# Filler matmuls on the tensor engine ahead of batch 0's score-maximum units

A Trainium2 kernel in raw Bass, reviewed for correctness before it was run.

## The reference

~~~python
import numpy as np
import jax
import jax.numpy as jnp
def _softmax(x, axis=-1):
    return jax.nn.softmax(x, axis=axis)
def _gelu(x):
    return jax.nn.gelu(x, approximate=True)
def _silu(x):
    return jax.nn.silu(x)
def _sigmoid(x):
    return jax.nn.sigmoid(x)
def _layernorm(x, axis=-1, eps=1e-05):
    m = jnp.mean(x, axis=axis, keepdims=True)
    v = jnp.var(x, axis=axis, keepdims=True)
    return (x - m) / jnp.sqrt(v + eps)
def _scatter_add(tgt, idx, src, axis=0):
    return tgt.at[idx].add(src)
def _segment_sum(src, seg, n):
    return jax.ops.segment_sum(src, seg, n)
kernel_name = 'mk_flamingo_gated_d1_seqx_r4_16dc65'
def setup_inputs(seed: int=0):
    np.random.seed(seed)
    _w = jnp.asarray
    def _rec_inputs():
        import jax
        import jax.numpy as jnp
        _rk = jax.random.key(seed)
        x = 7.22e-05 + 1 * jax.random.normal(jax.random.fold_in(_rk, 1), (8, 256, 512), jnp.float32)
        _lenS = 256 - jax.random.randint(jax.random.fold_in(_rk, 7), (8,), 0, max(1, 256 // 4) + 1, jnp.int32)
        _lenS2 = 256 - jax.random.randint(jax.random.fold_in(_rk, 8), (8,), 0, max(1, 256 // 4) + 1, jnp.int32)
        _ctx_2048P = jax.random.normal(jax.random.fold_in(_rk, 11), (8, 16, 512), jnp.float32)
        _ctx_2048c = jax.random.dirichlet(jax.random.fold_in(_rk, 511), 0.3 * jnp.ones((16,), jnp.float32), (8, 256))
        _ctx_2048t = jnp.einsum('bsk,bkd->bsd', _ctx_2048c, _ctx_2048P)
        _ctx_2048t = _ctx_2048t * jax.lax.rsqrt(jnp.mean(jnp.square(_ctx_2048t)) + 1e-12) * 0.953939
        ctx_2048 = 4.13588e-05 + 0.999923 * (_ctx_2048t + 0.3 * jax.random.normal(jax.random.fold_in(_rk, 611), (8, 256, 512), jnp.float32))
        _validS = jnp.arange(256)[None, :] < _lenS[:, None]
        _validS2 = jnp.arange(256)[None, :] < _lenS2[:, None]
        _causal = jnp.tril(jnp.ones((256, 256), dtype=bool))
        mask_SxS2_bc0 = jnp.logical_not(jnp.broadcast_to(_validS2[0:1, :], (256, 256)))
        mask_BxS2_bk0 = jnp.logical_not(jnp.broadcast_to(_validS2[:, :], (8, 256)))
        _g = jax.random.normal(jax.random.fold_in(_rk, 9001), (2, 1), jnp.float32)
        _g = jnp.sign(_g) * jnp.maximum(jnp.abs(_g), 1.0) + (_g == 0) * 1.0
        g_xattn = _g[0]
        g_ffn = _g[1]
        return (x, ctx_2048, mask_SxS2_bc0, mask_BxS2_bk0, g_xattn, g_ffn)
    x, ctx_2048, mask_SxS2_bc0, mask_BxS2_bk0, g_xattn, g_ffn = _rec_inputs()
    def _L0_xattn_setup():
        import jax, jax.numpy as jnp
        import numpy as np
        B, LQ, LKV = (4, 256, 256)
        HID, H, G = (512, 32, 8)
        HD = HID // H
        HPG = H // G
        key = jax.random.key(seed)
        ks = jax.random.split(key, 10)
        s = 0.02
        inp = {'X': jax.random.normal(ks[0], (B, LQ, HID), jnp.float32), 'encoder_output': jax.random.normal(ks[1], (B, LKV, HID), jnp.float32), 'causal_mask': jnp.triu(jnp.ones((LQ, LKV), bool), 1), 'padding_mask': jnp.zeros((B, LKV), bool).at[B // 2:, LKV - LKV // 4:].set(True), 'Wq': jax.random.normal(ks[2], (HID, HID), jnp.float32) * s, 'bq': jnp.zeros((HID,), jnp.float32), 'Wk': jax.random.normal(ks[3], (G * HD, HID), jnp.float32) * s, 'bk': jnp.zeros((G * HD,), jnp.float32), 'Wv': jax.random.normal(ks[4], (G * HD, HID), jnp.float32) * s, 'bv': jnp.zeros((G * HD,), jnp.float32), 'Wo': jax.random.normal(ks[5], (HID, HID), jnp.float32) * s, 'bo': jnp.zeros((HID,), jnp.float32)}
        return inp
    _L0_xattn_all = _L0_xattn_setup()
    _L0_xattn_in = {k: v for k, v in _L0_xattn_all.items() if k in ('Wq', 'bq', 'Wk', 'bk', 'Wv', 'bv', 'Wo', 'bo')}
    del _L0_xattn_all
    def _L0_ffn_setup():
        import jax, jax.numpy as jnp
        import numpy as np
        B, S, H, I = (1, 64, 512, 1536)
        def _quantized_matmul(x, w, scale):
            wq = w.astype(jnp.float8_e4m3fn).astype(x.dtype)
            y = jnp.einsum('bsi,io->bso', x, wq)
            return y * scale
        key = jax.random.key(seed)
        ks = jax.random.split(key, 7)
        return {'x': jax.random.normal(ks[0], (B, S, H), dtype=jnp.float32), 'gate_w': jax.random.normal(ks[1], (H, I), dtype=jnp.float32) * 0.02, 'up_w': jax.random.normal(ks[2], (H, I), dtype=jnp.float32) * 0.02, 'down_w': jax.random.normal(ks[3], (I, H), dtype=jnp.float32) * 0.02, 'gate_scale': jax.random.uniform(ks[4], (I,), dtype=jnp.float32, minval=0.5, maxval=1.5), 'up_scale': jax.random.uniform(ks[5], (I,), dtype=jnp.float32, minval=0.5, maxval=1.5), 'down_scale': jax.random.uniform(ks[6], (H,), dtype=jnp.float32, minval=0.5, maxval=1.5)}
    _L0_ffn_all = _L0_ffn_setup()
    _L0_ffn_in = {k: v for k, v in _L0_ffn_all.items() if k in ('gate_w', 'up_w', 'down_w', 'gate_scale', 'up_scale', 'down_scale')}
    del _L0_ffn_all
    return {'x': x, 'ctx_2048': ctx_2048, 'mask_SxS2_bc0': mask_SxS2_bc0, 'mask_BxS2_bk0': mask_BxS2_bk0, 'g_xattn': g_xattn, 'g_ffn': g_ffn, 'L0_xattn_Wq': _L0_xattn_in['Wq'], 'L0_xattn_bq': _L0_xattn_in['bq'], 'L0_xattn_Wk': _L0_xattn_in['Wk'], 'L0_xattn_bk': _L0_xattn_in['bk'], 'L0_xattn_Wv': _L0_xattn_in['Wv'], 'L0_xattn_bv': _L0_xattn_in['bv'], 'L0_xattn_Wo': _L0_xattn_in['Wo'], 'L0_xattn_bo': _L0_xattn_in['bo'], 'L0_ffn_gate_w': _L0_ffn_in['gate_w'], 'L0_ffn_up_w': _L0_ffn_in['up_w'], 'L0_ffn_down_w': _L0_ffn_in['down_w'], 'L0_ffn_gate_scale': _L0_ffn_in['gate_scale'], 'L0_ffn_up_scale': _L0_ffn_in['up_scale'], 'L0_ffn_down_scale': _L0_ffn_in['down_scale']}
def reference(x, ctx_2048, mask_SxS2_bc0, mask_BxS2_bk0, g_xattn, g_ffn, L0_xattn_Wq, L0_xattn_bq, L0_xattn_Wk, L0_xattn_bk, L0_xattn_Wv, L0_xattn_bv, L0_xattn_Wo, L0_xattn_bo, L0_ffn_gate_w, L0_ffn_up_w, L0_ffn_down_w, L0_ffn_gate_scale, L0_ffn_up_scale, L0_ffn_down_scale):
    import jax
    import jax.numpy as jnp
    def _L0_xattn_ref(X, encoder_output, causal_mask, padding_mask, Wq, bq, Wk, bk, Wv, bv, Wo, bo):
        import jax, jax.numpy as jnp
        import numpy as np
        B, LQ, LKV = (4, 256, 256)
        HID, H, G = (512, 32, 8)
        HD = HID // H
        HPG = H // G
        b = X.shape[0]
        q = X @ Wq.T + bq
        k = encoder_output @ Wk.T + bk
        v = encoder_output @ Wv.T + bv
        q = q.reshape(b, LQ, G, HPG, HD).transpose(0, 2, 3, 1, 4)
        k = k.reshape(b, LKV, G, HD).transpose(0, 2, 1, 3)
        v = v.reshape(b, LKV, G, HD).transpose(0, 2, 1, 3)
        scores = jnp.einsum('bgrqd,bgkd->bgrqk', q, k) / jnp.sqrt(jnp.float32(HD))
        scores = jnp.where(causal_mask[None, None, None, :, :], -jnp.inf, scores)
        scores = jnp.where(padding_mask[:, None, None, None, :], -jnp.inf, scores)
        w = jax.nn.softmax(scores, axis=-1)
        out = jnp.einsum('bgrqk,bgkd->bgrqd', w, v)
        out = out.reshape(b, H, LQ, HD).transpose(0, 2, 1, 3).reshape(b, LQ, HID)
        return out @ Wo.T + bo
    def _L0_ffn_ref(x, gate_w, up_w, down_w, gate_scale, up_scale, down_scale):
        import jax, jax.numpy as jnp
        import numpy as np
        B, S, H, I = (1, 64, 512, 1536)
        def _quantized_matmul(x, w, scale):
            wq = w.astype(jnp.float8_e4m3fn).astype(x.dtype)
            y = jnp.einsum('bsi,io->bso', x, wq)
            return y * scale
        gate = jax.nn.silu(_quantized_matmul(x, gate_w, gate_scale))
        up = _quantized_matmul(x, up_w, up_scale)
        fuse = gate * up
        return _quantized_matmul(fuse, down_w, down_scale)
    x = x + jnp.tanh(g_xattn[0]) * _L0_xattn_ref(_layernorm(x, axis=-1), ctx_2048, mask_SxS2_bc0, mask_BxS2_bk0, L0_xattn_Wq, L0_xattn_bq, L0_xattn_Wk, L0_xattn_bk, L0_xattn_Wv, L0_xattn_bv, L0_xattn_Wo, L0_xattn_bo)
    x = x + jnp.tanh(g_ffn[0]) * _L0_ffn_ref(_layernorm(x, axis=-1), L0_ffn_gate_w, L0_ffn_up_w, L0_ffn_down_w, L0_ffn_gate_scale, L0_ffn_up_scale, L0_ffn_down_scale)
    return x
_drawn_inputs = setup_inputs
def setup_inputs(seed=0):
    import zlib
    import numpy as np
    out = dict(_drawn_inputs(seed))
    spreads = {'L0_xattn_bq': (0.0, 0.8),
     'L0_xattn_bk': (0.0, 0.8),
     'L0_xattn_bv': (0.0, 0.1),
     'L0_xattn_bo': (0.0, 0.1)}
    factors = {'L0_xattn_Wq': 8.0, 'L0_xattn_Wk': 8.0}
    for name, (base, spread) in spreads.items():
        noise = np.random.default_rng([zlib.crc32(name.encode()), seed]).standard_normal(out[name].shape)
        drawn = base * np.exp(spread * noise) if base else spread * noise
        out[name] = jnp.asarray(drawn.astype(out[name].dtype))
    for name, factor in factors.items():
        out[name] = (out[name] * factor).astype(out[name].dtype)
    return out
~~~

## The kernel before

This version passed the check below.

Parts that the change does not touch are left out, as marked.

~~~python
import concourse.bass as bass
from concourse import mybir
from contextlib import ExitStack
NB, L, D = 8, 256, 512
H, G, HD = 32, 8, 16
HPG = H // G
F = 1536
P = 128
TT = L // P
KT = D // P
FT = F // P
PAIRS = H // 2
KV = G * HD
SX = 4.0
SWQK = 16.0
SWVO = 256.0
SQK = SX * SWQK
SSC = SQK * SQK * 4.0
SM = 2048.0
SA = 64.0
SF = 64.0
BIG = 1.0e30
STEPS = 32
SUMS_AT = (1, 2)
WHEN = {
# ... lines 26 to 36 left out
ROWS_AT = ((WHEN["mrow", 1] - SUMS_AT[1]) // 4, (WHEN["mrow", 0] + STEPS - SUMS_AT[1]) // 4)
CHAINS = {
# ... lines 39 to 42 left out
A_USES, B_USES, C_USES = (len(chain) for chain in CHAINS.values())
A_HIGH = A_USES - 1
A_PLACE = {piece: n + 1 for n, piece in enumerate(CHAINS["a"])}
BANK = {
# ... lines 47 to 50 left out
SETUP = ["Wk", "columns", "Wq0", "Wq1", "Wq2", "Wq3", "Wv", "mask", "Wo0", "Wo1", "Wo2", "Wo3"]
SETUP_AT = {0: (0, 2), 9: (2, 6), 22: (6, 8), 28: (8, 12)}
GATES_AT = 24
RING = 4
# ... lines 55 to 79 left out
def xattn_ffn(nc, x, ctx, mask_qk, mask_pad, g_att, g_ffn, Wq, bq, Wk, bk, Wv, bv, Wo, bo,
              gate_w, up_w, down_w, gate_s, up_s, down_s, ident_in, spread_in, out):
    f32, f16, f8, u8 = mybir.dt.float32, mybir.dt.float16, mybir.dt.float8e4, mybir.dt.uint8
    ALU, ACT = mybir.AluOpType, mybir.ActivationFunctionType
    es = ExitStack()
    with es:
        def sb(name, shape, dt):
            return es.enter_context(nc.sbuf_tensor(name, shape, dt))
        def sem(name):
            return es.enter_context(nc.semaphore(name))
        wq_h, wq_l = sb("wq_h", [P, KT, D], f16), sb("wq_l", [P, KT, D], f16)
        wo_h, wo_l = sb("wo_h", [P, KT, D], f16), sb("wo_l", [P, KT, D], f16)
        wk_h, wk_l = sb("wk_h", [P, KT, KV], f16), sb("wk_l", [P, KT, KV], f16)
# ... lines 93 to 147 left out
        sc = [es.enter_context(nc.psum_tensor(f"sc{i}", [P, 2 * D], f32)) for i in range(2)]
        av = es.enter_context(nc.psum_tensor("av", [P, D], f32))
        work = [es.enter_context(nc.psum_tensor(f"work{i}", [P, D], f32)) for i in range(3)]
        q_dram = nc.dram_tensor("q_scratch", [2, D, L], f16, kind="Internal").ap()
        k_dram = nc.dram_tensor("k_scratch", [2, KV, L], f16, kind="Internal").ap()
# ... lines 153 to 213 left out
        def weight(name):
            if name in ("Wk", "Wv"):
                return (wk_h[:, :, :], wk_l[:, :, :], SWQK) if name == "Wk" else (wv_h[:, :, :], wv_l[:, :, :], SWVO)
            k = int(name[2])
            return (wq_h[:, k, :], wq_l[:, k, :], SWQK) if name[1] == "q" else (wo_h[:, k, :], wo_l[:, k, :], SWVO)
        block = es.enter_context(nc.Block())
        @block.sync
# ... lines 221 to 411 left out
        def _(act):
# ... lines 413 to 425 left out
            def steps(r, par):
                for step in range(STEPS):
# ... lines 428 to 437 left out
                    for name, n, b, odd in pieces(r, par, step):
# ... lines 439 to 470 left out
                        if name == "mrow":
                            act.wait_ge(mr_ready, 2 * b + n + 1)
                            past(act, mr_in, 64 * (2 * b + n))
                            act.activation(nm[:, :], av[0:H // 2, 0:L], ACT.Copy, scale=-1.0 / SM)
                            act.activation(nm_h[:, :], av[0:H // 2, 0:L], ACT.Copy,
                                           scale=-1.0 / SM).then_inc(mr_high, 1)
                        if name == "split_att":
# ... lines 478 to 507 left out
            def sums(b, g):
                act.wait_ge(av_ready, 8 * b + g + 1)
                past(act, att_in[g // 4], 128 * b)
                past(act, den_in, 64 * b)
                act.activation(un[:, g, :], av[:, 0:L], ACT.Copy).then_inc(un_ready, 1)
            iterations(act, steps)
        @block.vector
# ... lines 515 to 520 left out
                dve.wait_ge(tanh_g, 1)
                dve.tensor_scalar(tgbo[:, :], tgbo[:, :], tg[:, 0:1], None, ALU.mult)
                dve.tensor_scalar(tgo[:, :], tg[:, 0:1], 1.0 / (SWVO * SA), None, ALU.mult)
                dve.tensor_scalar(dsb[:, :], dsb[:, :], tg[:, 1:2], 1.0 / SF, ALU.mult,
                                  ALU.mult).then_inc(gates_ready, 1)
            def set_up(first, behind):
                for n in range(first, behind):
                    bank = sc[n % 4 // 2][:, D * (n % 2):D * (n % 2) + D]
                    if SETUP[n] == "mask":
                        dve.wait_ge(set_ready, n + 1)
                        dve.tensor_scalar(mask_k[:, :, :], bank.rearrange("p (t l) -> p t l", t=TT), -BIG, None,
                                          ALU.mult).then_inc(set_free, 1)
                        dve.tensor_scalar(mask_q[:, :, :], mask_f[:, :, :], -BIG, None, ALU.mult).then_inc(masks_f, 1)
                    elif SETUP[n] == "columns":
                        dve.wait_ge(set_ready, n + 1)
                        dve.tensor_scalar(padc_all[:, :], bank[:, 0:row_bq], -BIG, None, ALU.mult)
                        dve.tensor_scalar(bq_c[:, :], bank[:, row_bq:row_bk], SQK, None, ALU.mult)
                        dve.tensor_scalar(bk_c[:, :], bank[:, row_bk:row_gs], SQK, None, ALU.mult)
                        dve.tensor_scalar(tanh_s[:, :], bank[:, row_gs:row_us], 0.5 / SX, None, ALU.mult)
                        dve.tensor_scalar(gs_c[:, :], bank[:, row_gs:row_us], 0.5 * SF / (SX * SX), None,
                                          ALU.mult).then_inc(columns_ready, 1)
                        dve.wait_ge(columns_ready, 1)
                        dve.tensor_tensor(fuse_s[:, :], bank[:, row_us:row_us + FT], gs_c[:, :],
                                          ALU.mult).then_inc(set_free, 1)
                    else:
                        w_h, w_l, scale = weight(SETUP[n])
                        dve.wait_ge(set_high, sum(name[0] == "W" for name in SETUP[:n + 1]))
                        dve.scalar_tensor_tensor(out=w_l, in0=bank, scalar=scale, in1=w_h, op0=ALU.mult,
                                                 op1=ALU.subtract).then_inc(set_free, 1)
            dve.wait_ge(ld_cols, 80)
            dve.tensor_copy(rows_in[0:NB * TT, :], padc_u8[:, :]).then_inc(rows_f, 1)
            def tile_stats(which, b, t, src):
                dve.bn_stats(bst[which][:, t, :], src[:, t, :]).then_inc(stats[which], 1)
            def piece(name, n, b, odd):
                bank = bank_of(name, n)
                if name == "stats1":
                    past(dve, ld_x, 16 * (b + 1))
                    for t in range(TT):
                        tile_stats(0, b, t, xin)
                    variance(0, b)
                if name in ("shift1", "shift2"):
                    i = int(name[-1]) - 1
                    dve.wait_ge(rstd[i], b + 1)
                    dve.scalar_tensor_tensor(out=nb_[i][:, :], in0=mv[i][:, :, 0], scalar=-1.0, in1=rs[i][:, :],
                                             op0=ALU.mult, op1=ALU.mult).then_inc(shift[i], 1)
                if name == "xT":
                    dve.wait_ge(a_high, A_HIGH * b + A_PLACE[name, n])
                    dve.tensor_tensor(xl[:, 2 * n:2 * n + 2, :], halves(bank),
                                      xh[:, 2 * n:2 * n + 2, :], ALU.subtract).then_inc(a_free, 1)
                if name == "q":
                    dve.wait_ge(a_high, A_HIGH * b + A_PLACE[name, n])
                    for i in range(2):
                        k = 2 * n + i
                        last = dve.scalar_tensor_tensor(out=ql[:, k, :], in0=bank[:, L * i:L * (i + 1)],
                                                        scalar=bq_c[:, k:k + 1], in1=qh[:, k, :], op0=ALU.add,
                                                        op1=ALU.subtract)
                    last.then_inc(a_free, 1)
                if name == "cT":
                    dve.wait_ge(a_high, A_HIGH * b + A_PLACE[name, n])
                    dve.scalar_tensor_tensor(out=cl[:, 2 * n:2 * n + 2, :], in0=halves(bank),
                                             scalar=SX, in1=ch[:, 2 * n:2 * n + 2, :], op0=ALU.mult,
                                             op1=ALU.subtract).then_inc(a_free, 1)
                if name == "k":
                    dve.wait_ge(a_high, A_HIGH * b + A_PLACE[name, n])
                    dve.scalar_tensor_tensor(out=kl[:, :], in0=bank[:, 0:L], scalar=bk_c[:, :],
                                             in1=kh[:, :], op0=ALU.add, op1=ALU.subtract).then_inc(a_free, 1)
                if name == "v":
                    dve.wait_ge(a_ready, A_USES * b + A_PLACE[name, n])
                    if isinstance(b, int) and b < 2:
                        dve.wait_ge(consts_pool, 1)
                    past(dve, av_ready, 8 * (b - 1))
                    for t in range(TT):
                        last = dve.scalar_tensor_tensor(
                            out=va[odd][:, t, :, 0:HD],
                            in0=bank[:, KV * t:KV * (t + 1)].rearrange("p (g d) -> p g d", d=HD),
                            scalar=1.0 / (SX * SWVO), in1=bv_b[:, :].rearrange("p (g d) -> p g d", d=HD),
                            op0=ALU.mult, op1=ALU.add)
                    last.then_inc(a_free, 1)
                if name == "recip":
                    dve.wait_ge(den_in, 64 * (b + 1))
                    dve.reciprocal(rden[:, :], den[:, :]).then_inc(recip_done, 1)
                    dve.wait_ge(recip_done, b + 1)
                    past(dve, b_ready, B_USES * (b - 1) + 2)
                    dve.tensor_scalar(rd[0:H, :], rden[:, :], SA, None, ALU.mult).then_inc(rd_high, 1)
                    dve.wait_ge(rd_high, b + 1)
                    dve.scalar_tensor_tensor(out=rd[H:2 * H, :], in0=rden[:, :], scalar=SA, in1=rd[0:H, :],
                                             op0=ALU.mult, op1=ALU.subtract).then_inc(rd_ready, 1)
                if name == "spread":
                    dve.wait_ge(b_ready, B_USES * b + n + 1)
                    dve.wait_ge(att_in[n], 128 * (b + 1))
                    dve.tensor_tensor(att[:, 2 * n:2 * n + 2, :], halves(bank),
                                      att_u[:, 2 * n:2 * n + 2, :], ALU.mult).then_inc(b_free, 1)
                if name == "out":
                    dve.wait_ge(b_ready, B_USES * b + n + 3)
                    dve.wait_ge(xb_ready, b + 1)
                    past(dve, y_ready, 2 * (b - 1))
                    dve.scalar_tensor_tensor(out=x2[odd][:, n, :], in0=bank[:, :], scalar=tgo[:, :], in1=xb[:, n, :],
                                             op0=ALU.mult, op1=ALU.add).then_inc(b_free, 1)
                    dve.wait_ge(b_free, B_USES * b + n + 3)
                    tile_stats(1, b, n, x2[odd])
                    if n == 1:
                        variance(1, b)
                if name == "x2T":
                    dve.wait_ge(x2_high, 2 * b + n + 1)
                    dve.tensor_tensor(h2_l[:, 2 * n:2 * n + 2, :], halves(bank),
                                      h2_h[:, 2 * n:2 * n + 2, :], ALU.subtract).then_inc(b_free, 1)
                if name == "gu":
                    dve.wait_ge(tanh_done, FT * b + n + 1)
                    dve.wait_ge(ff_done, FT * b + n + 1)
                    dve.scalar_tensor_tensor(out=ga[:, n % RING, :], in0=th[:, n % RING, :], scalar=1.0,
                                             in1=bank[:, 0:L], op0=ALU.add,
                                             op1=ALU.mult).then_inc(c_free, 1)
                if name == "down_b":
                    dve.wait_ge(c_ready, C_USES * b + FT + n + 1)
                    dve.wait_ge(stored[n], 16 * (b + 1))
                    dve.tensor_tensor(yt[:, n, :], bank[:, :], dsb[:, :], ALU.mult).then_inc(c_free, 1)
            def variance(which, b):
                passed(stats[which], 2 * (b + 1))
                for t in range(TT):
                    last = dve.bn_aggr(mv[which][:, t, :], bst[which][:, t, :])
                last.then_inc(bnagg[which], 1)
                dve.wait_ge(bnagg[which], b + 1)
                dve.tensor_scalar(ve[which][:, :], mv[which][:, :, 1], 1e-5, 1.0 / (SX * SX), ALU.add,
                                  ALU.mult).then_inc(vareps[which], 1)
            def steps(r, par):
                for step in range(STEPS):
                    u, k = step // 4, step % 4
                    unit = m_unit(r, step)
                    if unit is not None:
                        off, g, t = unit
                        b, p_ = r + off, (par if off == 0 else 1 - par)
                        past(dve, mq_ready, 2 * (b + 1))
                        past(dve, m_free, 16 * b + 2 * g + t - 1)
                        passed(m_ready, 16 * b + 2 * g + t + 1)
                        for j in range(HPG):
                            pair, hf = 2 * g + j // 2, j % 2
                            col = 16 * (g // 4) + 8 * hf + pair % 8
                            last = dve.tensor_tensor_reduce(junk[:, HPG * t + j, :], sc[k][:, place(j)],
                                                            mq[p_][:, t, :], 1.0, -3.4e38, ALU.add, ALU.max,
                                                            mx[:, t, col:col + 1])
                        last.then_inc(m_free, 1)
                    if k > 1 and there(r, 0):
                        kt = k - 2
                        past(dve, padc_ready, r + 1)
                        dve.wait_ge(t_ready, 16 * r + 2 * u + kt + 1)
                        past(dve, av_ready, 8 * r + u - 1)
                        dve.scalar_tensor_tensor(
                            out=ws[:, 2 * (u % 2) + kt, :, :], in0=sc[kt][:, :].rearrange("p (j l) -> p j l", j=HPG),
                            scalar=padc[par][:, kt:kt + 1], in1=mask_k[:, kt:kt + 1, :].broadcast_to([P, HPG, L]),
                            op0=ALU.add, op1=ALU.add).then_inc(t_free, 1)
                    late = pieces(r, par, step - 1) if step else pieces(r - 1, 1 - par, STEPS - 1)
                    for name, n, b, odd in late:
                        piece(name, n, b, odd)
                    if isinstance(r, int) and r == -2:
                        if step == 14:
                            dve.wait_ge(ld_mask, 16)
                            dve.tensor_copy(mask_f[:, :, :], mask_u8[:, :, :]).then_inc(masks_f, 1)
                            dve.wait_ge(masks_f, 1)
                        if step in SETUP_AT:
                            set_up(*SETUP_AT[step])
                        if step == GATES_AT:
                            gates()
            iterations(dve, steps)
        @block.tensor
        def _(pe):
            mm = pe.matmul
            def set_up(first, behind):
                for n in range(first, behind):
                    bank = sc[n % 4 // 2][:, D * (n % 2):D * (n % 2) + D]
                    if n >= 4:
                        pe.wait_ge(set_free, n - 3)
                    if n == 0:
                        pe.wait_ge(ld_ident, 16)
                    if SETUP[n] in ("Wq0", "Wo0"):
                        pe.wait_ge(ld_wq if SETUP[n] == "Wq0" else ld_wo, 16)
                    if SETUP[n] in ("Wk", "Wv"):
                        pe.wait_ge(ld_wk if SETUP[n] == "Wk" else ld_wv, 16)
                        st = st_k if SETUP[n] == "Wk" else st_v
                        for k in range(KT):
                            last = pe.transpose(bank[:, k * P:(k + 1) * P], st[:, k * P:(k + 1) * P], ident[:, :])
                    elif SETUP[n] == "mask":
                        pe.wait_ge(masks_f, 1)
                        for kt in range(TT):
                            for t in range(TT):
                                last = pe.transpose(bank[:, kt * L + t * P:kt * L + (t + 1) * P],
                                                    mask_f[:, t, kt * P:(kt + 1) * P], ident[:, :])
                    elif SETUP[n] == "columns":
                        pe.wait_ge(rows_f, 1)
                        rows = row_us + FT
                        last = pe.transpose(bank[:, 0:rows], rows_in[:, :], ident[0:rows, 0:rows])
                    else:
                        k = int(SETUP[n][2])
                        for t in range(KT):
                            last = pe.transpose(bank[:, t * P:(t + 1) * P], st_q[:, t, k * P:(k + 1) * P],
                                                ident[:, :])
                    last.then_inc(set_ready, 1)
            def work_bank(piece, b):
                for chain, count in bank_waits(piece, b).items():
                    past(pe, {"a": a_free, "b": b_free, "c": c_free}[chain], count)
                return work[BANK[piece]]
            def maxima(b, g, t, p_, k):
                if g == 0 and t == 0:
                    pe.wait_ge(qs_in, 96 * (b + 1))
                    pe.wait_ge(ks_in, 96 * (b + 1))
                    if isinstance(b, int) and b == 0:
                        pe.wait_ge(set_free, len(SETUP))
                past(pe, m_free, 16 * b + 2 * g - 1 + t)
                past(pe, t_free, 16 * (b - 1) + 2 * (g + 2) + t + 1 if g < 6 else 16 * b + 2 * (g - 6) + t + 1)
                for j in range(HPG):
                    pair, at = 2 * g + j // 2, 64 * (j % 2)
                    last = mm(sc[k][:, place(j)], qs[p_][at:at + 3 * HD, pair, t * P:(t + 1) * P],
                              ks[p_][at:at + 3 * HD, g, :], start=True, stop=True)
                last.then_inc(m_ready, 1)
            def scores(b, g, kt, p_):
                if g in (0, 4) and kt == 0:
                    pe.wait_ge(mr_in, 64 * (2 * b + g // 4 + 1))
                past(pe, t_free, 16 * b + 2 * g + kt - 1)
                done = 16 * b + 2 * (g + 5) + kt + 1
                past(pe, m_free, min(done, 16 * NB) if isinstance(done, int) else done)
                for j in range(HPG):
                    pair, at = 2 * g + j // 2, 64 * (j % 2)
                    last = mm(sc[kt][:, place(j)], ks[p_][at:at + 3 * HD + 2, g, kt * P:(kt + 1) * P],
                              qs[p_][at:at + 3 * HD + 2, pair, :], start=True, stop=True)
                last.then_inc(t_ready, 1)
            def weighted(b, g, kt, p_):
                pe.wait_ge(exp_done, 16 * b + 2 * g + kt + 1)
                if kt == 0:
                    past(pe, un_ready, 8 * b + g)
                    rows = 2 * b + (1 if g < ROWS_AT[0] else 2 if g < ROWS_AT[1] else 3)
                    past(pe, mr_high, min(rows, 2 * NB) if isinstance(rows, int) else rows)
                for j in range(HPG):
                    last = mm(av[32 * j:32 * (j + 1), 0:L], va[p_][:, kt, g, :],
                              ws[:, 2 * (g % 2) + kt, 2 * (j % 2) + j // 2, :], start=kt == 0, stop=kt == TT - 1)
                if kt == TT - 1:
                    last.then_inc(av_ready, 1)
            def piece(name, n, b):
                if name == "xT":
                    if n == 0:
                        pe.wait_ge(normed[0], 2 * (b + 1))
                    bank = work_bank((name, n), b)
                    for i in range(2):
                        for t in range(TT):
                            last = pe.transpose(bank[:, L * i + P * t:L * i + P * (t + 1)],
                                                xn[:, t, (2 * n + i) * P:(2 * n + i + 1) * P], ident[:, :])
                    last.then_inc(a_ready, 1)
                if name == "q":
                    if isinstance(b, int) and b == 0 and n == 0:
                        pe.wait_ge(set_free, 6)
                    pe.wait_ge(a_free, A_USES * b + A_PLACE["xT", 1])
                    bank = work_bank((name, n), b)
                    for i in range(2):
                        cols = slice((2 * n + i) * P, (2 * n + i + 1) * P)
                        for k in range(KT):
                            for s, (w, d) in enumerate(three(wq_h, wq_l, xh, xl)):
                                last = mm(bank[:, L * i:L * (i + 1)], w[:, k, cols], d[:, k, :],
                                          start=k == 0 and s == 0, stop=k == KT - 1 and s == 2)
                    last.then_inc(a_ready, 1)
                if name == "cT":
                    if n == 0:
                        pe.wait_ge(ld_c, 16 * (b + 1))
                    bank = work_bank((name, n), b)
                    for i in range(2):
                        for t in range(TT):
                            last = pe.transpose(bank[:, L * i + P * t:L * i + P * (t + 1)],
                                                cin[:, t, (2 * n + i) * P:(2 * n + i + 1) * P], ident[:, :])
                    last.then_inc(a_ready, 1)
                if name == "k":
                    if isinstance(b, int) and b == 0:
                        pe.wait_ge(set_free, 1)
                    pe.wait_ge(a_free, A_USES * b + A_PLACE["cT", 1])
                    bank = work_bank((name, n), b)
                    for k in range(KT):
                        for s, (w, d) in enumerate(three(wk_h, wk_l, ch, cl)):
                            last = mm(bank[:, 0:L], w[:, k, :], d[:, k, :], start=k == 0 and s == 0,
                                      stop=k == KT - 1 and s == 2)
                    last.then_inc(a_ready, 1)
                if name == "v":
                    if isinstance(b, int) and b == 0:
                        pe.wait_ge(set_free, 7)
                    bank = work_bank((name, n), b)
                    for t in range(TT):
                        for k in range(KT):
                            for s, (w, d) in enumerate(three(wv_h, wv_l, ch, cl)):
                                last = mm(bank[:, KV * t:KV * (t + 1)], d[:, k, t * P:(t + 1) * P], w[:, k, :],
                                          start=k == 0 and s == 0, stop=k == KT - 1 and s == 2)
                    last.then_inc(a_ready, 1)
                if name == "mrow":
                    pe.wait_ge(m_free, 16 * b + 8 * (n + 1))
                    past(pe, un_ready, 8 * b + ROWS_AT[0] if n == 1 else 8 * (b - 1) + ROWS_AT[1])
                    for t in range(TT):
                        last = pe.transpose(av[0:H // 2, P * t:P * (t + 1)], mx[:, t, 16 * n:16 * (n + 1)],
                                            ident[:, :])
                    last.then_inc(mr_ready, 1)
                if name == "spread":
                    if n == 0:
                        pe.wait_ge(rd_ready, b + 1)
                    bank = work_bank((name, n), b)
                    for i in range(2):
                        last = mm(bank[:, L * i:L * (i + 1)], spread[:, 2 * n + i, :], rd[:, :], start=True,
                                  stop=True)
                    last.then_inc(b_ready, 1)
                if name == "out":
                    if n == 0:
                        pe.wait_ge(at_ready, 2 * (b + 1))
                    bank = work_bank((name, n), b)
                    for k in range(KT):
                        for s, (d, w) in enumerate(((at_h, wo_h), (at_h, wo_l), (at_l, wo_h))):
                            last = mm(bank[:, :], d[:, k, n * P:(n + 1) * P], w[:, k, :], start=k == 0 and s == 0,
                                      stop=k == KT - 1 and s == 2)
                    last.then_inc(b_ready, 1)
                if name == "x2T":
                    if n == 0:
                        pe.wait_ge(normed[1], 2 * (b + 1))
                    bank = work_bank((name, n), b)
                    for i in range(2):
                        for t in range(TT):
                            last = pe.transpose(bank[:, L * i + P * t:L * i + P * (t + 1)],
                                                x2n[:, t, (2 * n + i) * P:(2 * n + i + 1) * P], ident[:, :])
                    last.then_inc(b_ready, 1)
                if name == "gu":
                    if n == 0 and isinstance(b, int) and b == 0:
                        pe.wait_ge(f8_done, len(slabs))
                    if n == 0:
                        pe.wait_ge(b_free, B_USES * b + 6)
                    bank = work_bank((name, n), b)
                    if not isinstance(b, int):
                        pe.sem_inc(pe_passed, 1)
                    for i, w in enumerate((wg8, wu8)):
                        for k in range(KT):
                            for s, d in enumerate((h2_h, h2_l)):
                                last = mm(bank[:, L * i:L * (i + 1)], w[:, k, n * P:(n + 1) * P], d[:, k, :],
                                          start=k == 0 and s == 0, stop=k == KT - 1 and s == 1)
                    last.then_inc(c_ready, 1)
                if name in ("down_a", "down_b"):
                    half = name == "down_b"
                    bank = work[BANK["down", n]] if half else work_bank(("down", n), b)
                    if n == 0:
                        pe.wait_ge(fl_ready, RING + FT * b + (FT if half else FT // 2))
                    if not isinstance(b, int):
                        pe.sem_inc(pe_passed, 1)
                    for c in range(FT // 2 * half, FT // 2 * (half + 1)):
                        for s, d in enumerate((f_h, f_l)):
                            last = mm(bank[:, :], d[:, c, n * P:(n + 1) * P], wd8[:, c, :], start=c == 0 and s == 0,
                                      stop=c == FT - 1 and s == 1)
                    if half:
                        last.then_inc(c_ready, 1)
            def steps(r, par):
                for step in range(STEPS):
                    u, k = step // 4, step % 4
                    if isinstance(r, int) and r == -2 and step in SETUP_AT:
                        set_up(*SETUP_AT[step])
                    unit = m_unit(r, step)
                    if unit is not None:
                        off, g, t = unit
                        maxima(r + off, g, t, par if off == 0 else 1 - par, k)
                    if k > 1 and there(r, 0):
                        scores(r, u, k - 2, par)
                    if k in SUMS_AT and u == 0 and there(r, -1):
                        weighted(r - 1, 7, SUMS_AT.index(k), 1 - par)
                    if k in SUMS_AT and u > 0 and there(r, 0):
                        weighted(r, u - 1, SUMS_AT.index(k), par)
                    for name, n, b, odd in pieces(r, par, step):
                        piece(name, n, b)
            iterations(pe, steps)
_INS = ["x", "ctx_2048", "mask_SxS2_bc0", "mask_BxS2_bk0", "g_xattn", "g_ffn", "L0_xattn_Wq", "L0_xattn_bq",
        "L0_xattn_Wk", "L0_xattn_bk", "L0_xattn_Wv", "L0_xattn_bv", "L0_xattn_Wo", "L0_xattn_bo", "L0_ffn_gate_w",
        "L0_ffn_up_w", "L0_ffn_down_w", "L0_ffn_gate_scale", "L0_ffn_up_scale", "L0_ffn_down_scale"]
def kernel(**inputs):
    import numpy as np
    import concourse.bacc as bacc
    from concourse.bass_utils import run_bass_kernel_spmd
    nc = bacc.Bacc("TRN2", target_bir_lowering=False, num_devices=1)
    arrays, args = {}, []
    to = np.zeros((2, H, KT, P), np.float16)
    for g in range(G):
        for j in range(HPG):
            at = 64 * (g % 2) + HD * j
            to[:, j * G + g, g // 2, at:at + HD] = 1.0
    consts = {"ident": np.eye(P, dtype=np.float32), "spread": to.reshape(2 * H, KT, P)}
    for name in _INS + list(consts):
        a = np.ascontiguousarray(inputs[name] if name in inputs else consts[name])
        if a.dtype == np.bool_:
            a = a.view(np.uint32)
        arrays[f"in_{name}"] = a
        args.append(nc.dram_tensor(f"in_{name}", a.shape, mybir.dt.from_np(a.dtype), kind="ExternalInput").ap())
    args.append(nc.dram_tensor("out_x", (NB, L, D), mybir.dt.float32, kind="ExternalOutput").ap())
    xattn_ffn(nc, *args)
    r = run_bass_kernel_spmd(nc, [arrays], core_ids=[0])
    return r.results[0]["out_x"]
~~~

## The change

The change keeps the PE array active while the pipeline fills, so that the clock gate has released before the first real attention work. Ahead of each score-maximum unit of batch 0, `keep_busy` issues eight fp16 matmuls on the already prepared `wq_h` weights. Their results go to the upper half of the `av` PSUM bank, columns `L:2 * L`, which nothing reads. No semaphores are added, and later batches keep their schedule.

~~~diff
--- before.py
+++ after.py
@@ -717,14 +717,19 @@
             def work_bank(piece, b):
                 for chain, count in bank_waits(piece, b).items():
                     past(pe, {"a": a_free, "b": b_free, "c": c_free}[chain], count)
                 return work[BANK[piece]]
+            def keep_busy():
+                for _ in range(8):
+                    mm(av[:, L:2 * L], wq_h[:, 0, 0:P], wq_h[:, 0, 0:L], start=True, stop=True)
             def maxima(b, g, t, p_, k):
                 if g == 0 and t == 0:
                     pe.wait_ge(qs_in, 96 * (b + 1))
                     pe.wait_ge(ks_in, 96 * (b + 1))
                     if isinstance(b, int) and b == 0:
                         pe.wait_ge(set_free, len(SETUP))
+                if b == 0:
+                    keep_busy()
                 past(pe, m_free, 16 * b + 2 * g - 1 + t)
                 past(pe, t_free, 16 * (b - 1) + 2 * (g + 2) + t + 1 if g < 6 else 16 * b + 2 * (g - 6) + t + 1)
                 for j in range(HPG):
                     pair, at = 2 * g + j // 2, 64 * (j % 2)
~~~

## The check

The check is the build for the chip, then a run in the instruction-level simulator with its race detector on. The run must end, and the outputs must be finite and agree with the reference within bounds. The ways it can end:

A. it passes
B. a data race: two accesses to the same memory (SBUF, PSUM or DRAM) that nothing orders, a PSUM bank conflict among them
C. a semaphore race: a wait that different increments can meet, or an increment or clear that is not ordered with a wait and can change what the wait sees
D. deadlock or hang: instructions wait on each other for ever, whether the build finds the cycle, the simulator stops, or the run times out
E. NaN or inf turns up in an output or on the way
F. wrong values: finite, but they differ from the reference by more than the check allows
G. a read of memory that was never written or still holds another tile's data, or an access out of bounds
H. the build refuses the kernel: no space, an operand or instruction that the hardware rules do not allow, or a check of the builder such as low-precision accumulation
I. the chip stops the program with an error

## The review, before the run

**Operands.** `wq_h[:, 0, 0:P]` and `wq_h[:, 0, 0:L]` give a 128x128 stationary and a 128x256 moving operand in f16. The output `av[:, L:2 * L]` is 256 fp32 columns inside one bank, so shapes and dtypes are legal. `wq_h` is complete by then. The first unit runs `pe.wait_ge(set_free, len(SETUP))` before `keep_busy()`, and DVE gives `set_free` for Wq0 only after waiting on `set_high`. This is no unwritten read.

**Position of the calls.** `sc` has two entries and `maxima` indexes `sc[k]`, so units run only at k = 0 and 1. From the `t_free` counts, batch r has g=5,6,7 at u=0,1,2 of iteration r. Batch r+1 has g=0..4 at u=3..7. For batch 0 the filler therefore runs at steps 12 to 29 of r=-1, and at steps 0,1,4,5,8,9 of r=0.

**Written-bits.** Each filler matmul has `start=True`, which clears the bits of the whole `av` bank, columns `0:L` included. With `SUMS_AT = (1, 2)`, `weighted` kt=0 runs at k=1 after that step's `maxima`, and kt=1 runs at k=2. No filler falls between them, so the two-matmul sum survives. The transposes in `mrow` do not accumulate. Values look right.

**`av` bank against ScalarE.** The bank is one 2 KiB bank of 512 fp32 columns. PE writes its lower half in `weighted` and `mrow`. ScalarE reads that half in `sums` and in the two `nm`/`nm_h` activations. The old writers wait for those reads: `past(pe, un_ready, 8 * b + g)` and `past(pe, mr_high, ...)` in `weighted`, and `past(pe, un_ready, ...)` in `mrow`. `keep_busy` waits for neither, and it is issued before even the `m_free` and `t_free` waits of its own unit.

- **r=0, step 8.** `weighted(0,0,1)` ends at step 6 and raises `av_ready` to 1. ScalarE may then run `act.activation(un[:, g, :], av[:, 0:L], ...)`. PE issues `scores(0,1,1)` at step 7, waiting for `t_free` 2 and `m_free` 14, both from DVE. It then issues the filler of `maxima(0,7,0)`. The wait for `un_ready` 1 comes only at step 9, in `weighted(0,1,0)`, and step 9's own filler also precedes it.
- **End of r=-1.** `mrow(0,0)` needs `m_free` 8, so it follows the g=3 units at steps 24 and 25. Fillers follow at steps 28 and 29 and at 0 and 1 of r=0. The first visible PE wait that implies ScalarE has finished reading is `mr_in` 64 in `scores(0,0,0)`, at step 2. With no scores in r=-1, PE can reach these fillers quickly, while both `nm` activations may be reading partitions 0 to 15.

The columns are disjoint but the bank and quadrants are the same. The Trainium skill's PSUM page says that a TensorE write and a ScalarE read in one bank and quadrant collide whatever their columns. The existing code respects this: DVE in `gu` waits for `tanh_done` before it reads the bank.

A wait in an omitted piece might order one of these pairs through ScalarE's program order. It is unlikely to order all of them.

**`b == 0`.** Other places write `isinstance(b, int) and b == 0`. With a symbolic `b`, the new test may be false, true or refused. If true, the filler enters every trip and exposes more reads. This is a small build risk.

**Semaphores and progress.** The filler increments and waits on nothing, so all counts stay as they were and no wait cycle is added. `work` and `sc` banks are untouched. `wq_h` is only read, after set-up.

**Least trusted place.** The fillers into `av` between `mr_ready` and `mr_high`, and between `av_ready` and `un_ready`. The remaining doubt is whether the detector counts disjoint columns of one bank.

Chances: A 13%, B 79%, C 1%, D 1%, E 1%, F 2%, G 1%, H 2%, I 0%.

Forecast: B

## The result

The version failed with a data race.

~~~text
PsumBankConflict: PSUM bank conflict (core 0): Activation READ(av) and the earlier PE WRITE(av) both use PSUM bank 4, partitions 0-31, and nothing orders them: the earlier instruction is PE instruction #303 and engine Activation is only synchronized with PE instructions through #295. Two engines may not access one 2048-byte PSUM bank within the same 32-partition quadrant at the same time, reads included and whether or not their bytes overlap (here partitions 0-127 on PE and 0-15 on Activation): the bank is one single-ported RAM per partition and the hardware does not arbitrate. On trn2 the NEFF runs to completion and NRT reports TRAINIUM_NC_ERROR_TYPE_PSUM_COLLISION (NRT_EXEC_COMPLETED_WITH_ERR, code 1004), a colliding read can return corrupted data and a colliding Activation or DVE write is mostly dropped; measured for every pairing of a PE write, an Activation read or write and a DVE read or write in one block, clean across quadrants and across banks. Order the two with a semaphore wait, or put them on different banks. (neuron-cc's scheduler fences such pairs, in a pass concourse does not run; Tile serializes the accesses to each PSUM bank.)
Prior Instruction I-5525 :  PE Matmult out=[dt.float32@av_set+256:[[512, 128], [1, 256]]] in=[dt.float16@wq_h_set:[[2048, 128], [1, 256]], dt.float16@wq_h_set:[[2048, 128], [1, 128]]] start_tensor_calc=True stop_tensor_calc=True tile_size=(128, 128) tile_position=(0, 0) 
Current Instruction I-1451 : ACT Activation wait:S[mr_ready]>=1 out=[dt.float32@nm_set:[[256, 16], [1, 256]]] in=[dt.float32@av_set:[[512, 16], [1, 256]], 0, -0.00048828125, 0] func=ActivationFunctionType.Copy 
~~~

## The repair

A later version passed the same check. Against the failing version:

~~~diff
--- before.py
+++ after.py
@@ -721,19 +721,19 @@
             def keep_busy():
                 for _ in range(8):
                     mm(av[:, L:2 * L], wq_h[:, 0, 0:P], wq_h[:, 0, 0:L], start=True, stop=True)
             def maxima(b, g, t, p_, k):
                 if g == 0 and t == 0:
                     pe.wait_ge(qs_in, 96 * (b + 1))
                     pe.wait_ge(ks_in, 96 * (b + 1))
                     if isinstance(b, int) and b == 0:
                         pe.wait_ge(set_free, len(SETUP))
-                if b == 0:
+                if b == 0 and g < 4:
                     keep_busy()
                 past(pe, m_free, 16 * b + 2 * g - 1 + t)
                 past(pe, t_free, 16 * (b - 1) + 2 * (g + 2) + t + 1 if g < 6 else 16 * b + 2 * (g - 6) + t + 1)
                 for j in range(HPG):
                     pair, at = 2 * g + j // 2, 64 * (j % 2)
                     last = mm(sc[k][:, place(j)], qs[p_][at:at + 3 * HD, pair, t * P:(t + 1) * P],
                               ks[p_][at:at + 3 * HD, g, :], start=True, stop=True)
                 last.then_inc(m_ready, 1)
             def scores(b, g, kt, p_):
~~~

## Why

**The fault.** `keep_busy` writes columns `L:2 * L` of `av`, and ScalarE reads columns `0:L` of the same tensor. `av` is `[P, D]` in f32, which is 512 fp32 columns, exactly one 2 KiB bank. The two halves share no bytes, but they share the bank and the quadrants. The filler calls were added without any wait that covers ScalarE's reads.

**The pair in the message.** The read is an Activation into `nm` with `wait:S[mr_ready]>=1`. From `act.wait_ge(mr_ready, 2 * b + n + 1)`, the value 1 means b = 0, n = 0: the first `mrow` of batch 0. The write is a PE Matmult with output `av_set+256`, one of the filler matmuls.

**The order of events.**

1. PE's `mrow` for b = 0, n = 0 waits for `m_free` 8, so units g = 0..3 with both t are done. It then transposes into `av[0:H // 2, ...]` and raises `mr_ready`.
2. That increment lets ScalarE read `av[0:H // 2, 0:L]`, once for `nm` and once for `nm_h`.
3. PE goes on in its own queue to the units with g >= 4. At the top of each, `if b == 0:` calls `keep_busy()`. The call stands ahead of the unit's `m_free` and `t_free` waits, and neither of those counts ScalarE's work anyway.

The existing code protects the next ordinary writer of the lower half: `weighted` waits on `mr_high` and `un_ready`. `keep_busy` waits on neither. So the read follows the transposes, but nothing places the later filler before or after the read.

ScalarE is synchronized with PE through #295 and the write is #303. The gap of eight fits one whole `keep_busy` call directly behind the last `mrow` transpose. The numbering is not explained above, so this is a fit and no proof. Any filler from g < 4 would already be covered by `mr_ready`, so the reported one belongs to a unit with g >= 4.

**The repair.** Its only changed line is `if b == 0 and g < 4:`. It leaves 8 of batch 0's 16 units with fillers, 64 matmuls in place of 128.

It works by order of first use. Every remaining filler precedes, in PE's queue, the matmuls of a unit with g < 4. `mrow` for n = 0 must come after all eight of those units, because it waits for `m_free` 8. Matmuls complete in program order, so the `mr_ready` increment implies that every filler has finished.

Every ScalarE read of `av` that is shown waits on `mr_ready` or `av_ready`, and for batch 0 both come later than the last filler. No batch precedes batch 0, so no older read is open. This is a real cure and not a silencing of the check: the accesses are now ordered by an existing semaphore.

**Not settled.** The tool message shows one finding. By the shown code, the fillers at g = 7 (steps 8 and 9 of r=0) had the same kind of gap against `sums` and `un_ready`, but no run reported that pair. The repair removes those fillers too. Nothing above shows whether the fillers, before or after the repair, make the kernel faster.

## On a chip

Yes, if the two overlap in time: the Trainium skill's PSUM page reports that a TensorE write and a ScalarE read in one bank and quadrant, disjoint columns included, raise `PSUM_COLLISION` and that colliding readers mostly get wrong data. Here the reported read produces `nm`, and the one behind it `nm_h`. This version was not run on a chip, so whether its timing really makes them meet is not shown.

## The review in hindsight

The review was right in both letter and cause. The step that decided it was listing every reader of the `av` bank, noting which waits the old writers hold, and finding that "`keep_busy` waits for neither". Treating the bank as the unit, despite the disjoint columns, carried the forecast.

The pair the tool reported is the second bullet, "End of r=-1", with the `nm` activation behind `mr_ready`. The review put the `un` read at r=0 first. That pair lacks a wait of the same kind (`un_ready` in place of `mr_high`), but it comes later and was not reported.

The doubt about the bare `b == 0` with a symbolic `b` is closed: the repaired version keeps that test and passes. The skill's PSUM page already answered, for the hardware, the last doubt about disjoint columns, so 13% for a pass was somewhat generous.

## What to carry to other kernels

When work that nobody reads is given a spare corner of a PSUM tensor, check the whole bank and not the bytes. List every engine that reads or writes that bank, and find the wait that orders the new write against each of them.

A new writer must be ordered against each of those accesses that another engine makes in a quadrant it shares: for example by waits like those of the old writers, at counts that fit its own place, or by a place in the queue ahead of the increment that releases the first reader, with no read from an earlier use still open. Filler that is harmless before a buffer's first use can race as soon as the same call is repeated after it.
